# A change to a kernel

A Trainium2 kernel in raw Bass. Each change is traced through the code before it is run; then its result is given, and at the end why.

## The inputs

From the reference program:

~~~python
kernel_name = 'mk_adj_preln_d4_adj_r2_51e902'
~~~

The reference program's inputs, by name, type and shape:

~~~text
x: float32 [32, 256, 256]
adj: int32 [256, 256]
L0_gnn_W: float32 [256, 256]
L0_gnn_a_src: float32 [256]
L0_gnn_a_dst: float32 [256]
L1_gnn_W_heads: float32 [4, 256, 256]
L1_gnn_a_heads: float32 [4, 512]
L1_gnn_W_out: float32 [1024, 256]
L1_gnn_a_out: float32 [512]
L1_gnn_w1: float32 [256, 256]
L1_gnn_b1: float32 [256]
L1_gnn_w2: float32 [256, 256]
L1_gnn_b2: float32 [256]
L1_gnn_ln_gamma: float32 [256]
L1_gnn_ln_beta: float32 [256]
L2_gnn_W: float32 [256, 512]
L2_gnn_b: float32 [256]
L3_gnn_Wq: float32 [256, 256]
L3_gnn_bq: float32 [256]
L3_gnn_Wk: float32 [256, 256]
L3_gnn_bk: float32 [256]
L3_gnn_Wv: float32 [256, 256]
L3_gnn_bv: float32 [256]
L3_gnn_Wo: float32 [256, 256]
L3_gnn_bo: float32 [256]
~~~

## The kernel

This version passes the check below. Parts that the changes do not touch are left out, as marked.

~~~python
from contextlib import ExitStack
import concourse.bass as bass
from concourse import mybir
f32 = mybir.dt.float32
f32r = mybir.dt.float32r
i32 = mybir.dt.int32
ALU = mybir.AluOpType
ACT = mybir.ActivationFunctionType
AX = mybir.AxisListType
P = 128
NB, N, D = 32, 256, 256
T = N // P
K = D // P
# ... lines 14 to 20 stand in the diff
SLOPE = [0.2] + [0.01] * (H1 + 1)
GATS = 2 + H1
ROUNDS = GATS + H3
SCALE = float(DH) ** -0.5
LN0, LN1, LNF, LN2, LN3 = range(5)
NLN = 5
TURN = {LN0: 0, LN1: 1, LN2: 2, LN3: 3}
def slot_steps():
    def norm(n):
        out = [("stats", n), ("coef", n), ("norm", n)]
        return out + ([("turn", n), ("hi", n), ("lo", n)] if n in TURN else [])
    def soften(g):
        return [("dst", g), ("dmax", g), ("leak", g), ("logit", g), ("prob", g)]
# ... lines 34 to 63 left out
def build(nc, x, adj, W0, a0s, a0d, W1, a1, WO1, aO1, w1, b1, w2, b2, gam, bet, W2, b2g,
          Wq, bq, Wk, bk, Wv, bv, Wo, bo, out):
    with ExitStack() as ctx:
# ... lines 67 to 70 left out
        def per_slot(name, shape, dt=f32):
            return [sb(f"{name}{s}", shape, dt) for s in range(SLOTS)]
        def sems(name):
            return [sem(f"{name}{s}") for s in range(SLOTS)]
        ident = sb("ident", [P])
        w0h, w0l = sb("w0h", [K, D + 2], f32r), sb("w0l", [K, D + 2], f32r)
        w1h, w1l = sb("w1h", [K, H1 * D], f32r), sb("w1l", [K, H1 * D], f32r)
        a1h, a1l = sb("a1h", [K, 2 * H1], f32r), sb("a1l", [K, 2 * H1], f32r)
        wout = sb("wout", [H1 * K, D + 2])
        wup, wdown = sb("wup", [K, D]), sb("wdown", [K, D])
        w2h, w2l = sb("w2h", [K, 2 * D], f32r), sb("w2l", [K, 2 * D], f32r)
        wqh, wql = sb("wqh", [K, D], f32r), sb("wql", [K, D], f32r)
        wkh, wkl = sb("wkh", [K, D], f32r), sb("wkl", [K, D], f32r)
        wvh, wvl = sb("wvh", [K, D], f32r), sb("wvl", [K, D], f32r)
        woT = sb("woT", [K, D])
        mask = sb("mask", [T, N])
        adjT = sb("adjT", [T, N], f32r)
        deg = sb("deg", [T])
# ... lines 89 to 91 left out
        gamb, betb, bob = sb("gamb", [D]), sb("betb", [D]), sb("bob", [D])
        bcol = sb("bcol", [4 * K])
# ... lines 94 to 101 stand in the diff
        VE, NM, RS, NMR = (per_slot(n, [T]) for n in ("VE", "NM", "RS", "NMR"))
        VAL = per_slot("VAL", [T, H1 * D])
        SD = per_slot("SD", [T, 2 * H1])
# ... lines 105 to 130 stand in the diff
        set_dve, set_pool, set_pe = sem("set_dve"), sem("set_pool"), sem("set_pe")
        reducing = sem("reducing")
# ... lines 133 to 152 stand in the diff
            return [[(name, s, late, arg) for name, arg in steps] for s in group]
        def walk(eng, handlers):
# ... lines 155 to 159 left out
            with eng.Fori(0, ITERS - 1) as it:
                run(merge(tag(second, GA, 0) + tag(first, GB, 0)), it)
                run(merge(tag(first, GA, 1) + tag(second, GB, 0)), it)
            run(merge(tag(second, GA, 0) + tag(first, GB, 0)), ITERS - 1)
            run(merge(tag(second, GB, 0)), ITERS - 1)
        def wait(eng, s_, it, per_pass, n):
            eng.wait_ge(s_, it * per_pass + n)
        raw = {n: ET[0][:, 2 * j:2 * j + 2, :] for j, n in enumerate(("Wq", "Wk", "Wv", "Wo"))}
# ... lines 168 to 180 stand in the diff
                 (w2h, w2l, slice(0, D)), (w2h, w2l, slice(D, 2 * D)), (woT, None, whole)]
        TURN_SRC = [adjf[:, :, :], raw["Wq"], raw["Wk"], raw["Wv"], raw2[:, :, 0:D], raw2[:, :, D:2 * D], raw["Wo"]]
# ... lines 183 to 186 left out
        with nc.Block() as block:
            @block.sync
            def _(sp):
                def bc(v):
                    return v.partition_broadcast(P)
                g0 = [(adji, adj.rearrange("(t p) n -> p t n", p=P)),
                      (wup[:, :, :], w1.rearrange("(t p) n -> p t n", p=P)),
# ... lines 194 to 203 left out
                g3 = [(degb[:, 0, :], bc(b2g)), (degb[:, 1, :], bc(b2g)), (ffnb[:, :], bc(b2)),
                      (gamb[:, :], bc(gam)), (betb[:, :], bc(bet)), (bob[:, :], bc(bo))]
                g3 += [(brow[2 * j:2 * j + 2, :], v.rearrange("(t p) -> t p", p=P)) for j, v in enumerate((b1, bq, bk, bv))]
                for j, g in enumerate((g0, g1, g2, g3)):
                    for dst, src in g:
                        sp.dma_start(dst, src).then_inc(w_in[j], 16)
                w_counts.extend(16 * len(g) for g in (g0, g1, g2, g3))
                def rows(dram, it, s):
                    return dram[bass.ds(it * SLOTS + s, 1), :, :].rearrange("a (t p) d -> p (a t) d", p=P)
                for s in range(SLOTS):
                    sp.dma_start(X[s][:, :, :], rows(x, 0, s)).then_inc(x_in[s], 16)
                with sp.Fori(0, ITERS - 1) as it:
                    for s in range(SLOTS):
                        wait(sp, xb_up[s], it, 3, 3)
# ... lines 218 to 227 stand in the diff
            def _(pool):
                pool.memset(ident[:, :], 0.0).then_inc(set_pool, 1)
# ... lines 230 to 232 left out
                pool.affine_select(out=ident[:, :], in_=ident[:, :], compare_op=ALU.not_equal, fill=1.0,
                                   base=0, pattern=[[-1, P]], channel_multiplier=1).then_inc(set_pool, 1)
                pool.wait_ge(set_dve, SET_ALL)
                def coef(s, it, n):
                    wait(pool, stats[s], it, NLN, n + 1)
                    pool.tensor_tensor(NM[s][:, :], zero[:, :], MV[s][:, :, 0], ALU.subtract)
                    pool.tensor_scalar(VE[s][:, :], MV[s][:, :, 1], EPS, 1.0, ALU.add, ALU.mult)
                    pool.drain()
# ... lines 241 to 248 stand in the diff
                        add_bias(s, it, 2)
                def add_bias(s, it, j):
                    for t in range(T):
                        b = (betb[:, :], degb[:, t, :], bob[:, :])[j]
# ... lines 253 to 267 stand in the diff
                act.wait_ge(set_dve, SET_ALL)
                def norm(s, it, n):
                    wait(act, coef_up[s], it, NLN, n + 1)
                    f = ACT.Identity if n == LNF else ACT.Relu
                    src = Y if n == LNF else X
                    for t in range(T):
                        ins = act.activation(HN[s][:, t, :], src[s][:, t, :], f, bias=NMR[s][:, t:t + 1],
# ... lines 275 to 344 stand in the diff
            @block.vector
            def _(dve):
                count = [0]
                def mark(ins):
                    count[0] += 1
                    ins.then_inc(set_dve, 1)
                def split(hi, lo, src):
                    mark(dve.tensor_copy(hi, src))
                    dve.wait_ge(set_dve, count[0])
                    mark(dve.tensor_tensor(lo, src, hi.bitcast(f32), ALU.subtract))
                dve.wait_ge(w_in[0], w_counts[0])
                mark(dve.tensor_copy(adjf[:, :, :], adji))
# ... lines 357 to 370 left out
                for t in range(K):
                    for j in range(2):
                        dot(WA[:, t, j:j + 1], raw0[:, t, :], a0b[:, j, :])
                        for h in range(H1):
                            dot(WA1[:, t, j * H1 + h:j * H1 + h + 1], raw1[:, t, h * D:(h + 1) * D], av[:, 2 * h + j, :])
                for t in range(H1 * K):
                    for j in range(2):
                        dot(wout[:, t, D + j:D + j + 1], wout[:, t, 0:D], aOb[:, j, :])
                split(w0h[:, :, 0:D], w0l[:, :, 0:D], raw0)
                split(w0h[:, :, D:D + 2], w0l[:, :, D:D + 2], WA[:, :, :])
# ... lines 381 to 391 stand in the diff
                    elif hi is adjT:
                        mark(dve.tensor_copy(adjT[:, :, :], src))
                    else:
# ... lines 395 to 401 stand in the diff
                    if n == LN0:
                        wait(dve, x_in[s], it, 16, 16)
                    src = Y if n == LNF else X
                    for t in range(T):
                        dve.bn_stats(ST[s][:, t, :], src[s][:, t, :])
                    dve.drain()
                    for t in range(T):
                        ins = dve.bn_aggr(MV[s][:, t, :], ST[s][:, t, :])
# ... lines 410 to 429 stand in the diff
                        wait(dve, prob_up[s], it, ROUNDS, g)
# ... lines 431 to 437 stand in the diff
                    dve.drain()
                    dve.tensor_tensor(U[s][:, :], NDM[s][:, :], SD[s][:, :, h], ALU.subtract)
                    dve.drain()
                    dve.scalar_tensor_tensor(NMX[s][:, :], U[s][:, :], SLOPE[g], U[s][:, :], ALU.mult, ALU.min)
                def logit(s, it, g):
# ... lines 443 to 449 stand in the diff
                    wait(dve, prob_up[s], it, ROUNDS, r + 1)
                    ins = dve.reciprocal(RI[r % 2][s][:, :], SUM[r % 2][s][:, :])
                    if r == 0:
                        dve.drain()
                        ins = dve.tensor_tensor(RI[0][s][:, :], RI[0][s][:, :], linked[:, :], ALU.mult)
                    ins.then_inc(rinv_up[s], 1)
                def x0(s, it, _):
# ... lines 457 to 465 stand in the diff
                    if e:
# ... lines 467 to 520 stand in the diff
                def onorm(s, it, h):
                    r = GATS + h
                    rinv(s, it, r)
# ... lines 524 to 537 stand in the diff
                           "elu": elu, "eT": eT, "ysum": ysum, "x1": x1, "mlo": mlo, "self": own, "x2": x2,
                           "ks": ks, "smax": smax, "onorm": onorm, "done": finish})
            @block.tensor
            def _(pe):
                pe.wait_ge(set_pool, 4)
# ... lines 543 to 549 stand in the diff
                    if n > 2:
                        pe.wait_ge(set_dve, TURN_MARKS[n - 3])
# ... lines 552 to 563 stand in the diff
                def three(bank, stat, mov):
                    ops = [(k, a, b) for k in range(K) for a, b in ((0, 0), (0, 1), (1, 0))]
                    for n, (k, a, b) in enumerate(ops):
                        last = pe.matmul(bank, stat(a, k), mov(b, k), start=(n == 0), stop=(n == len(ops) - 1))
                    return last
                def turn(s, it, n):
# ... lines 570 to 576 stand in the diff
                    return lambda a, k: (HH, HL)[a][s][:, k, t * P:(t + 1) * P]
                def h_all(s):
                    return lambda a, k: (HH, HL)[a][s][:, k, :]
                def proj(s, it, p):
# ... lines 581 to 726 stand in the diff
_INS = ['x', 'adj', 'L0_gnn_W', 'L0_gnn_a_src', 'L0_gnn_a_dst', 'L1_gnn_W_heads', 'L1_gnn_a_heads', 'L1_gnn_W_out',
# ... lines 728 to 745 left out
~~~

## The check

Each version is built for the chip and then run in the instruction-level simulator with its race detector on. The run must end, and the outputs must be finite and agree with the reference within bounds. A version can fail by a data race, a semaphore race, a deadlock, NaN or inf, wrong values, a read of memory that it has not written, or a refusal by the build. The simulator fills memory that was never written with NaN and refuses most reads of bytes that still belong to an earlier tile.

## Change 1, to the kernel above

~~~diff
--- before.py
+++ after.py
@@ -14,7 +14,7 @@
 H1 = 4
 H3 = 8
 DH = D // H3
-SLOTS = 2
+SLOTS = 4
 ITERS = NB // SLOTS
 EPS = 1e-5
 MASKED = -1e30
@@ -94,8 +94,6 @@
         b1c, bqc, bkc, bvc = (bcol[:, K * j:K * j + K] for j in range(4))
         minus_half, zero = sb("minus_half", [T]), sb("zero", [T])
         X = per_slot("X", [T, D])
-        XB = per_slot("XB", [T, D])
-        XO = per_slot("XO", [T, D])
         HN = per_slot("HN", [T, D])
         HH, HL = per_slot("HH", [K, N], f32r), per_slot("HL", [K, N], f32r)
         ST, MV = per_slot("ST", [T, 6]), per_slot("MV", [T, 2])
@@ -105,26 +103,37 @@
         NAS = per_slot("NAS", [T, H1])
         SMX = [per_slot(f"SMX{j}_", [T]) for j in range(2)]
         NDM, U, NMX = per_slot("NDM", [T]), per_slot("U", [T]), per_slot("NMX", [T])
-        LG = [per_slot(f"LG{j}_", [T, N]) for j in range(2)]
+        LG = per_slot("LG", [T, N])
         LK = per_slot("LK", [T, N])
-        PR = [per_slot(f"PR{j}_", [T, N]) for j in range(2)]
+        PR = per_slot("PR", [T, N])
+        PT = per_slot("PT", [T, N])
         SUM = [per_slot(f"SUM{j}_", [T]) for j in range(2)]
         RI = [per_slot(f"RI{j}_", [T]) for j in range(2)]
-        PT = per_slot("PT", [T, N])
-        EX, PO, EL = per_slot("EX", [T, D]), per_slot("PO", [T, D]), per_slot("EL", [T, D])
+        EL = per_slot("EL", [T, D])
         ET = per_slot("ET", [H1 * K, N])
-        OT = per_slot("OT", [K, N])
-        F1 = per_slot("F1", [K, N])
-        Y = per_slot("Y", [T, D])
-        MH, ML = per_slot("MH", [T, D], f32r), per_slot("ML", [T, D], f32r)
+        EX, F1, Y = HN, PT, LK
+        MH, ML = HH, HL
+        XB = EL
+        OT = [v[:, 0:K, :] for v in ET]
+        XO = [v[:, K:2 * K, :] for v in ET]
+        SG = [LG, LK]
         QT = [v[:, :, 0:N] for v in VAL]
         KT = [v[:, :, N:2 * N] for v in VAL]
         VV = [v[:, :, 2 * N:3 * N] for v in VAL]
         O3 = [v[:, :, 3 * N:4 * N] for v in VAL]
         def banks(name):
             return [ctx.enter_context(nc.psum_tensor(f"{name}{s}", [P, 512], f32)) for s in range(SLOTS)]
-        turnb, probb, mm0, mm1 = banks("turnb"), banks("probb"), banks("mm0"), banks("mm1")
-        mmb = [[mm0[s], mm1[s]] for s in range(SLOTS)]
+        bankA, bankB = banks("bankA"), banks("bankB")
+        AB = [[bankA[s], bankB[s]] for s in range(SLOTS)]
+        def s_bank(s, h):
+            return AB[s][1 - h % 2]
+        def t_bank(s, h):
+            return AB[s][1 - h % 2]
+        HN_BANK = {LN0: 0, LN1: 1, LN2: 0, LN3: 1}
+        def dst_bank(s, g):
+            return AB[s][1 if g == 1 else 0]
+        def m_bank(s, h):
+            return AB[s][h % 2]
         def two(ap):
             return ap[:, :].rearrange("p (t n) -> p t n", t=2)
         w_in = [sem(f"w_in{j}") for j in range(4)]
@@ -133,20 +142,18 @@
         x_in, stored = sems("x_in"), sems("stored")
         stats, coef_up, normed = sems("stats"), sems("coef_up"), sems("normed")
         turned, hi_up, lo_up = sems("turned"), sems("hi_up"), sems("lo_up")
-        proj_up, vals_up, sdp_up, sd_up = sems("proj_up"), sems("vals_up"), sems("sdp_up"), sems("sd_up")
-        dst_up, dmax_up, nmx_up, leak_up, logit_up = (sems(n) for n in
-                                                      ("dst_up", "dmax_up", "nmx_up", "leak_up", "logit_up"))
+        dst_up, dmax_up, leak_up, logit_up = (sems(n) for n in ("dst_up", "dmax_up", "leak_up", "logit_up"))
         prob_up, pturned, pvals_up, mixed = sems("prob_up"), sems("pturned"), sems("pvals_up"), sems("mixed")
-        rinv_up = sems("rinv_up")
+        rinv_up, score_up, smax_up, o_up = sems("rinv_up"), sems("score_up"), sems("smax_up"), sems("o_up")
         expo_up, elu_up, eturned, eT_up = sems("expo_up"), sems("elu_up"), sems("eturned"), sems("eT_up")
-        x_up, xb_up = sems("x_up"), sems("xb_up")
-        up_up, relu_up, down_up, gb_up, gain_up = (sems(n) for n in
-                                                   ("up_up", "relu_up", "down_up", "gb_up", "gain_up"))
-        msg_up, mhi_up, mlo_up, self_up, nbr_up = (sems(n) for n in
-                                                   ("msg_up", "mhi_up", "mlo_up", "self_up", "nbr_up"))
-        qkv_up, qs_up, ks_up, vs_up = sems("qkv_up"), sems("qs_up"), sems("ks_up"), sems("vs_up")
-        score_up, smax_up, o_up = sems("score_up"), sems("smax_up"), sems("o_up")
-        oturned, oT_up, wo_up, done = sems("oturned"), sems("oT_up"), sems("wo_up"), sems("done")
+        xb_up, side_up, done = sems("xb_up"), sems("side_up"), sems("done")
+        product = sems("product")
+        moved = sems("moved")
+        taken = sems("taken")
+        PROJ0, PROJ1, PARTS, PROJ5, UP, DOWN, MSG, NBR, Q, KEY, V, WO = 1, 2, 6, 7, 8, 9, 10, 11, 12, 13, 14, 15
+        PRODUCTS = 15
+        M_VAL0, M_VAL1, M_VAL5, M_RELU, M_MSG, M_Q, M_V, M_O, MOVES = 1, 2, 6, 7, 8, 9, 10, 11, 11
+        T_SD0, T_SD1, T_SD5, T_MSG, T_OWN, T_KEY, TAKES = 1, 2, 3, 4, 5, 6, 6
         first, second = slot_steps()
         GA, GB = list(range(SLOTS // 2)), list(range(SLOTS // 2, SLOTS))
         def tag(steps, group, late):
@@ -168,13 +175,13 @@
         raw2 = VAL[0][:, 0:2, 0:2 * D]
         raw0 = VAL[0][:, :, 2 * D:3 * D]
         raw1 = VAL[1][:, :, :]
-        adji = PR[0][0][:, :, :].bitcast(i32)
-        adjf = PR[1][0]
+        adji = PR[0][:, :, :].bitcast(i32)
+        adjf = PR[1]
         av = ET[1]
         junk = LK[0]
         brow = LK[1][:, 0, 0:P]
-        a0b = PO[0]
-        aOb = PO[1]
+        a0b = EL[0]
+        aOb = EL[1]
         WA, WA1 = sb("WA", [K, 2]), sb("WA1", [K, 2 * H1])
         whole = slice(0, D)
         TURNS = [(adjT, None, whole), (wqh, wql, whole), (wkh, wkl, whole), (wvh, wvl, whole),
@@ -218,10 +225,10 @@
                         wait(sp, normed[s], it, NLN, NLN)
                         sp.dma_start(X[s][:, :, :], rows(x, it + 1, s)).then_inc(x_in[s], 16)
                         wait(sp, done[s], it, 1, 1)
-                        sp.dma_start(rows(out, it, s), XO[s][:, :, :]).then_inc(stored[s], 16)
+                        sp.dma_start(rows(out, it, s), XO[s]).then_inc(stored[s], 16)
                 for s in range(SLOTS):
                     wait(sp, done[s], ITERS - 1, 1, 1)
-                    sp.dma_start(rows(out, ITERS - 1, s), XO[s][:, :, :]).then_inc(stored[s], 16)
+                    sp.dma_start(rows(out, ITERS - 1, s), XO[s]).then_inc(stored[s], 16)
                 for s in range(SLOTS):
                     sp.wait_ge(stored[s], 16 * ITERS + 1)
             @block.gpsimd
@@ -241,8 +248,6 @@
                     pool.tensor_tensor(RS[s][:, :], VE[s][:, :], minus_half[:, :], ALU.pow)
                     pool.drain()
                     pool.tensor_tensor(NMR[s][:, :], NM[s][:, :], RS[s][:, :], ALU.mult).then_inc(coef_up[s], 1)
-                    if n == LN1:
-                        add_bias(s, it, 0)
                     if n == LN2:
                         add_bias(s, it, 1)
                     if n == LN3:
@@ -253,15 +258,16 @@
                         ins = pool.tensor_tensor(XB[s][:, t, :], X[s][:, t, :], b, ALU.add)
                     ins.then_inc(xb_up[s], 1)
                 def gb(s, it, _):
-                    wait(pool, eT_up[s], it, H1 + 1, H1 + 1)
+                    wait(pool, eturned[s], it, H1 + 1, H1 + 1)
                     for t in range(T):
                         ins = pool.tensor_tensor(EL[s][:, t, :], EL[s][:, t, :], ffnb[:, :], ALU.add)
-                    ins.then_inc(gb_up[s], 1)
+                    ins.then_inc(side_up[s], 1)
                 def gain(s, it, _):
                     wait(pool, normed[s], it, NLN, LNF + 1)
                     for t in range(T):
                         ins = pool.tensor_tensor(Y[s][:, t, :], HN[s][:, t, :], gamb[:, :], ALU.mult)
-                    ins.then_inc(gain_up[s], 1)
+                    ins.then_inc(side_up[s], 1)
+                    add_bias(s, it, 0)
                 walk(pool, {"coef": coef, "up": gb, "gain": gain})
             @block.scalar
             def _(act):
@@ -275,70 +281,71 @@
                                              scale=RS[s][:, t:t + 1])
                     ins.then_inc(normed[s], 1)
                 def hi(s, it, n):
-                    wait(act, turned[s], it, 4, TURN[n] + 1)
-                    act.activation(HH[s][:, :, :], two(turnb[s]), ACT.Copy).then_inc(hi_up[s], 1)
+                    wait(act, turned[s], it, 5, TURN[n] + 1)
+                    act.activation(HH[s][:, :, :], two(AB[s][HN_BANK[n]]), ACT.Copy).then_inc(hi_up[s], 1)
                 def vals(s, it, p):
-                    wait(act, proj_up[s], it, 6, p + 1)
+                    wait(act, product[s], it, PRODUCTS, PROJ5 if p == 5 else PROJ0 + p)
                     if p in (0, 5):
                         for t in range(T):
-                            ins = act.activation(VAL[s][:, t, 0:D], mmb[s][t][:, 0:D], ACT.Copy)
+                            ins = act.activation(VAL[s][:, t, 0:D], AB[s][t][:, 0:D], ACT.Copy)
                     else:
                         t, c = (p - 1) // 2, (p - 1) % 2
-                        ins = act.activation(VAL[s][:, t, c * 512:(c + 1) * 512], mmb[s][(p - 1) % 2][:, :], ACT.Copy)
-                    ins.then_inc(vals_up[s], 1)
+                        ins = act.activation(VAL[s][:, t, c * 512:(c + 1) * 512], AB[s][(p - 1) % 2][:, :], ACT.Copy)
+                    ins.then_inc(moved[s], 1)
                 def leak(s, it, g):
                     wait(act, dmax_up[s], it, GATS, g + 1)
                     h = g - 1 if 1 <= g <= H1 else 0
                     for t in range(T):
-                        ins = act.activation(LK[s][:, t, :], LG[0][s][:, t, :], ACT.Identity,
+                        ins = act.activation(LK[s][:, t, :], LG[s][:, t, :], ACT.Identity,
                                              bias=NAS[s][:, t, h:h + 1], scale=SLOPE[g])
                     ins.then_inc(leak_up[s], 1)
                 def prob(s, it, g):
                     wait(act, logit_up[s], it, GATS, g + 1)
                     for t in range(T):
-                        ins = act.activation(PR[g % 2][s][:, t, :], LG[0][s][:, t, :], ACT.Exp,
+                        ins = act.activation(PR[s][:, t, :], LG[s][:, t, :], ACT.Exp,
                                              bias=NMX[s][:, t:t + 1], scale=-1.0, accum_out=SUM[g % 2][s][:, t:t + 1])
                     ins.then_inc(prob_up[s], 1)
                 def sprob(s, it, h):
                     wait(act, smax_up[s], it, H3, h + 1)
                     r = GATS + h
                     for t in range(T):
-                        ins = act.activation(PR[r % 2][s][:, t, :], LG[h % 2][s][:, t, :], ACT.Exp,
+                        ins = act.activation(PR[s][:, t, :], SG[h % 2][s][:, t, :], ACT.Exp,
                                              bias=SMX[h % 2][s][:, t:t + 1], scale=-1.0,
                                              accum_out=SUM[r % 2][s][:, t:t + 1])
                     ins.then_inc(prob_up[s], 1)
                 def pvals(s, it, r):
                     wait(act, pturned[s], it, ROUNDS, r + 1)
-                    act.activation(PT[s][:, :, :], two(probb[s]), ACT.Copy).then_inc(pvals_up[s], 1)
+                    bank = bankB[s] if r < GATS else t_bank(s, r - GATS)
+                    act.activation(PT[s][:, :, :], two(bank), ACT.Copy).then_inc(pvals_up[s], 1)
                 def expo(s, it, e):
                     wait(act, rinv_up[s], it, ROUNDS, e + 2)
                     wait(act, mixed[s], it, ROUNDS, e + 2)
                     g = e + 1
                     for t in range(T):
-                        ins = act.activation(EX[s][:, t, :], mmb[s][g % 2][:, t * D:(t + 1) * D], ACT.Exp,
+                        ins = act.activation(EX[s][:, t, :], bankA[s][:, t * D:(t + 1) * D], ACT.Exp,
                                              scale=RI[g % 2][s][:, t:t + 1])
                     ins.then_inc(expo_up[s], 1)
                 def relu(s, it, _):
-                    wait(act, up_up[s], it, 1, 1)
+                    wait(act, product[s], it, PRODUCTS, UP)
                     for t in range(K):
-                        ins = act.activation(F1[s][:, t, :], mm0[s][:, t * N:(t + 1) * N], ACT.Relu, bias=b1c[:, t:t + 1])
-                    ins.then_inc(relu_up[s], 1)
+                        ins = act.activation(F1[s][:, t, :], bankA[s][:, t * N:(t + 1) * N], ACT.Relu, bias=b1c[:, t:t + 1])
+                    ins.then_inc(moved[s], 1)
                 def mhi(s, it, _):
-                    wait(act, msg_up[s], it, 1, 1)
-                    for t in range(T):
-                        ins = act.activation(MH[s][:, t, :], mmb[s][t][:, D:2 * D], ACT.Copy)
-                    ins.then_inc(mhi_up[s], 1)
+                    wait(act, product[s], it, PRODUCTS, MSG)
+                    for t in range(T):
+                        ins = act.activation(MH[s][:, t, :], AB[s][t][:, D:2 * D], ACT.Copy)
+                    ins.then_inc(moved[s], 1)
                 def qs(s, it, _):
-                    wait(act, qkv_up[s], it, 3, 1)
+                    wait(act, product[s], it, PRODUCTS, Q)
                     for t in range(K):
-                        ins = act.activation(QT[s][:, t, :], mm0[s][:, t * N:(t + 1) * N], ACT.Identity, bias=bqc[:, t:t + 1])
-                    ins.then_inc(qs_up[s], 1)
+                        ins = act.activation(QT[s][:, t, :], bankA[s][:, t * N:(t + 1) * N], ACT.Identity, bias=bqc[:, t:t + 1])
+                    ins.then_inc(moved[s], 1)
                 def vs(s, it, _):
-                    wait(act, qkv_up[s], it, 3, 3)
-                    act.activation(VV[s], two(probb[s]), ACT.Copy).then_inc(vs_up[s], 1)
+                    wait(act, product[s], it, PRODUCTS, V)
+                    act.activation(VV[s], two(bankA[s]), ACT.Copy).then_inc(moved[s], 1)
                 def oT(s, it, _):
-                    wait(act, oturned[s], it, 1, 1)
-                    act.activation(OT[s][:, :, :], two(probb[s]), ACT.Copy).then_inc(oT_up[s], 1)
+                    wait(act, turned[s], it, 5, 5)
+                    act.activation(OT[s], two(bankA[s]), ACT.Copy).then_inc(moved[s], 1)
                 walk(act, {"norm": norm, "hi": hi, "vals": vals, "leak": leak, "prob": prob, "sprob": sprob,
                            "pvals": pvals, "spvals": lambda s, it, h: pvals(s, it, GATS + h), "expo": expo,
                            "relu": relu, "mhi": mhi, "qs": qs, "vs": vs, "oT": oT})
@@ -381,11 +388,11 @@
                 split(w1h[:, :, :], w1l[:, :, :], raw1)
                 split(a1h[:, :, :], a1l[:, :, :], WA1[:, :, :])
                 dve.wait_ge(set_pe, 1)
-                mark(dve.tensor_copy(bcol[:, :], probb[0][:, 0:4 * K]))
+                mark(dve.tensor_copy(bcol[:, :], bankB[0][:, 0:4 * K]))
                 n = 0
                 for hi, lo, cols in TURNS:
                     n += 1
-                    src = two(turnb[n % 2])
+                    src = two(bankA[n % 2])
                     dve.wait_ge(set_pe, n + 1)
                     if hi is woT:
                         mark(dve.tensor_copy(woT[:, :, :], src))
@@ -395,7 +402,7 @@
                         split(hi[:, :, cols], lo[:, :, cols], src)
                     turn_marks.append(count[0])
                 dve.wait_ge(set_pe, n + 2)
-                mark(dve.tensor_tensor(bob[:, :], mm0[0][:, 0:D], bob[:, :], ALU.add))
+                mark(dve.tensor_tensor(bob[:, :], bankB[1][:, 0:D], bob[:, :], ALU.add))
                 assert count[0] == SET_ALL, count
                 assert turn_marks == TURN_MARKS, turn_marks
                 def stats_(s, it, n):
@@ -410,20 +417,20 @@
                     ins.then_inc(stats[s], 1)
                 def lo(s, it, n):
                     wait(dve, hi_up[s], it, 4, TURN[n] + 1)
-                    dve.tensor_tensor(HL[s][:, :, :], two(turnb[s]), HH[s][:, :, :].bitcast(f32),
+                    dve.tensor_tensor(HL[s][:, :, :], two(AB[s][HN_BANK[n]]), HH[s][:, :, :].bitcast(f32),
                                       ALU.subtract).then_inc(lo_up[s], 1)
                 def sd(s, it, l):
                     heads = H1 if l == 1 else 1
                     if l == 1:
-                        wait(dve, sdp_up[s], it, 1, 1)
-                        dve.tensor_copy(SD[s][:, :, :], turnb[s][:, 0:4 * H1].rearrange("p (t n) -> p t n", t=T))
+                        wait(dve, product[s], it, PRODUCTS, PARTS)
+                        dve.tensor_copy(SD[s][:, :, :], bankA[s][:, 0:4 * H1].rearrange("p (t n) -> p t n", t=T))
                     else:
-                        wait(dve, vals_up[s], it, 6, 6 if l else 1)
+                        wait(dve, moved[s], it, MOVES, M_VAL5 if l else M_VAL0)
                         for t in range(T):
-                            dve.tensor_copy(SD[s][:, t, 0:2], mmb[s][t][:, D:D + 2])
+                            dve.tensor_copy(SD[s][:, t, 0:2], AB[s][t][:, D:D + 2])
                     dve.drain()
                     dve.tensor_scalar(NAS[s][:, :, 0:heads], SD[s][:, :, 0:heads], -SLOPE[l], None,
-                                      ALU.mult).then_inc(sd_up[s], 1)
+                                      ALU.mult).then_inc(taken[s], 1)
                 def dmax(s, it, g):
                     wait(dve, dst_up[s], it, GATS, g + 1)
                     if g:
@@ -431,7 +438,7 @@
                     h = g - 1 if 1 <= g <= H1 else 0
                     dve.sem_inc(reducing, 1)
                     for t in range(T):
-                        ins = dve.tensor_tensor_reduce(out=LG[0][s][:, t, :], in0=turnb[s][:, 0:N], in1=mask[:, t, :],
+                        ins = dve.tensor_tensor_reduce(out=LG[s][:, t, :], in0=dst_bank(s, g)[:, 0:N], in1=mask[:, t, :],
                                                        scale=-1.0, scalar=3.0e38, op0=ALU.add, op1=ALU.min,
                                                        accum_out=NDM[s][:, t:t + 1])
                     ins.then_inc(dmax_up[s], 1)
@@ -443,7 +450,7 @@
                     wait(dve, leak_up[s], it, GATS, g + 1)
                     h = g - 1 if 1 <= g <= H1 else 0
                     for t in range(T):
-                        ins = dve.scalar_tensor_tensor(LG[0][s][:, t, :], LG[0][s][:, t, :], SD[s][:, t, h:h + 1],
+                        ins = dve.scalar_tensor_tensor(LG[s][:, t, :], LG[s][:, t, :], SD[s][:, t, h:h + 1],
                                                        LK[s][:, t, :], ALU.subtract, ALU.min)
                     ins.then_inc(logit_up[s], 1)
                 def rinv(s, it, r):
@@ -457,9 +464,8 @@
                     dve.drain()
                     wait(dve, mixed[s], it, ROUNDS, 1)
                     for t in range(T):
-                        ins = dve.scalar_tensor_tensor(X[s][:, t, :], mm0[s][:, t * D:(t + 1) * D], RI[0][s][:, t:t + 1],
+                        ins = dve.scalar_tensor_tensor(X[s][:, t, :], bankA[s][:, t * D:(t + 1) * D], RI[0][s][:, t:t + 1],
                                                        X[s][:, t, :], ALU.mult, ALU.add)
-                    ins.then_inc(x_up[s], 1)
                     dve.drain()
                 def elu(s, it, e):
                     g = e + 1
@@ -467,54 +473,54 @@
                         wait(dve, eturned[s], it, H1 + 1, e)
                     wait(dve, expo_up[s], it, H1 + 1, e + 1)
                     for t in range(T):
-                        dve.tensor_scalar(PO[s][:, t, :], mmb[s][g % 2][:, t * D:(t + 1) * D], RI[g % 2][s][:, t:t + 1],
+                        dve.tensor_scalar(EL[s][:, t, :], bankA[s][:, t * D:(t + 1) * D], RI[g % 2][s][:, t:t + 1],
                                           0.0, ALU.mult, ALU.max)
                     dve.drain()
-                    dve.scalar_tensor_tensor(EL[s][:, :, :], EX[s][:, :, :], 1.0, PO[s][:, :, :], ALU.min,
+                    dve.scalar_tensor_tensor(EL[s][:, :, :], EX[s][:, :, :], 1.0, EL[s][:, :, :], ALU.min,
                                              ALU.add).then_inc(elu_up[s], 1)
                 def eT(s, it, e):
                     wait(dve, eturned[s], it, H1 + 1, e + 1)
-                    dst = OT[s][:, :, :] if e == H1 else ET[s][:, 2 * e:2 * e + 2, :]
-                    dve.tensor_scalar(dst, two(turnb[s]), -1.0, None, ALU.add).then_inc(eT_up[s], 1)
+                    dst = OT[s] if e == H1 else ET[s][:, 2 * e:2 * e + 2, :]
+                    dve.tensor_scalar(dst, two(bankB[s]), -1.0, None, ALU.add).then_inc(eT_up[s], 1)
                 def ysum(s, it, _):
-                    wait(dve, gb_up[s], it, 1, 1)
-                    wait(dve, down_up[s], it, 1, 1)
-                    dve.tensor_tensor(Y[s][:, :, :], two(mm1[s]), EL[s][:, :, :], ALU.add)
+                    wait(dve, side_up[s], it, 2, 1)
+                    wait(dve, product[s], it, PRODUCTS, DOWN)
+                    dve.tensor_tensor(Y[s][:, :, :], two(bankB[s]), EL[s][:, :, :], ALU.add)
                     dve.drain()
                 def x1(s, it, _):
                     wait(dve, xb_up[s], it, 3, 1)
-                    wait(dve, gain_up[s], it, 1, 1)
-                    dve.tensor_tensor(X[s][:, :, :], Y[s][:, :, :], XB[s][:, :, :], ALU.add).then_inc(x_up[s], 1)
+                    wait(dve, side_up[s], it, 2, 2)
+                    dve.tensor_tensor(X[s][:, :, :], Y[s][:, :, :], XB[s][:, :, :], ALU.add)
                     dve.drain()
                 def mlo(s, it, _):
-                    wait(dve, mhi_up[s], it, 1, 1)
-                    for t in range(T):
-                        ins = dve.tensor_tensor(ML[s][:, t, :], mmb[s][t][:, D:2 * D], MH[s][:, t, :].bitcast(f32),
+                    wait(dve, moved[s], it, MOVES, M_MSG)
+                    for t in range(T):
+                        ins = dve.tensor_tensor(ML[s][:, t, :], AB[s][t][:, D:2 * D], MH[s][:, t, :].bitcast(f32),
                                                 ALU.subtract)
-                    ins.then_inc(mlo_up[s], 1)
+                    ins.then_inc(taken[s], 1)
                 def own(s, it, _):
                     wait(dve, xb_up[s], it, 3, 2)
                     for t in range(T):
-                        ins = dve.scalar_tensor_tensor(X[s][:, t, :], mmb[s][t][:, 0:D], deg[:, t:t + 1],
+                        ins = dve.scalar_tensor_tensor(X[s][:, t, :], AB[s][t][:, 0:D], deg[:, t:t + 1],
                                                        XB[s][:, t, :], ALU.mult, ALU.add)
-                    ins.then_inc(self_up[s], 1)
+                    ins.then_inc(taken[s], 1)
                     dve.drain()
                 def x2(s, it, _):
-                    wait(dve, nbr_up[s], it, 1, 1)
-                    dve.tensor_tensor(X[s][:, :, :], two(probb[s]), X[s][:, :, :], ALU.add).then_inc(x_up[s], 1)
+                    wait(dve, product[s], it, PRODUCTS, NBR)
+                    dve.tensor_tensor(X[s][:, :, :], two(bankA[s]), X[s][:, :, :], ALU.add)
                     dve.drain()
                 def ks(s, it, _):
-                    wait(dve, qkv_up[s], it, 3, 2)
+                    wait(dve, product[s], it, PRODUCTS, KEY)
                     for t in range(K):
-                        ins = dve.tensor_scalar(KT[s][:, t, :], mm1[s][:, t * N:(t + 1) * N], bkc[:, t:t + 1], None, ALU.add)
-                    ins.then_inc(ks_up[s], 1)
+                        ins = dve.tensor_scalar(KT[s][:, t, :], bankB[s][:, t * N:(t + 1) * N], bkc[:, t:t + 1], None, ALU.add)
+                    ins.then_inc(taken[s], 1)
                 def smax(s, it, h):
                     wait(dve, score_up[s], it, H3, h + 1)
                     if h >= 2:
                         wait(dve, prob_up[s], it, ROUNDS, GATS + h - 1)
                     dve.sem_inc(reducing, 1)
                     for t in range(T):
-                        ins = dve.tensor_tensor_reduce(out=LG[h % 2][s][:, t, :], in0=mmb[s][h % 2][:, t * N:(t + 1) * N],
+                        ins = dve.tensor_tensor_reduce(out=SG[h % 2][s][:, t, :], in0=s_bank(s, h)[:, t * N:(t + 1) * N],
                                                        in1=mask[:, t, :], scale=-SCALE, scalar=3.0e38, op0=ALU.add,
                                                        op1=ALU.min, accum_out=SMX[h % 2][s][:, t:t + 1])
                     ins.then_inc(smax_up[s], 1)
@@ -524,14 +530,14 @@
                     dve.drain()
                     wait(dve, mixed[s], it, ROUNDS, r + 1)
                     for t in range(T):
-                        ins = dve.tensor_scalar(O3[s][:, t, h * DH:(h + 1) * DH], turnb[s][:, t * DH:(t + 1) * DH],
+                        ins = dve.tensor_scalar(O3[s][:, t, h * DH:(h + 1) * DH], m_bank(s, h)[:, t * DH:(t + 1) * DH],
                                                 RI[r % 2][s][:, t:t + 1], None, ALU.mult)
                     ins.then_inc(o_up[s], 1)
                 def finish(s, it, _):
                     wait(dve, xb_up[s], it, 3, 3)
                     dve.wait_ge(stored[s], it * 16 + 1)
-                    wait(dve, wo_up[s], it, 1, 1)
-                    dve.tensor_tensor(XO[s][:, :, :], two(mm0[s]), XB[s][:, :, :], ALU.add).then_inc(done[s], 1)
+                    wait(dve, product[s], it, PRODUCTS, WO)
+                    dve.tensor_tensor(XO[s], two(bankB[s]), XB[s][:, :, :], ALU.add).then_inc(done[s], 1)
                 for s in range(SLOTS):
                     dve.sem_inc(stored[s], 1)
                 walk(dve, {"stats": stats_, "lo": lo, "sd": sd, "dmax": dmax, "logit": logit, "pvals": rinv, "x0": x0,
@@ -543,7 +549,7 @@
                 pe.wait_ge(w_in[2], w_counts[2])
                 pe.wait_ge(set_dve, 1)
                 pe.wait_ge(w_in[3], w_counts[3])
-                pe.transpose(probb[0][:, 0:4 * K], brow[0:4 * K, :], ident[0:4 * K, 0:4 * K]).then_inc(set_pe, 1)
+                pe.transpose(bankB[0][:, 0:4 * K], brow[0:4 * K, :], ident[0:4 * K, 0:4 * K]).then_inc(set_pe, 1)
                 n = 0
                 for hi, lo, cols in TURNS:
                     n += 1
@@ -552,12 +558,12 @@
                     for k in range(K):
                         for t in range(2):
                             src = TURN_SRC[n - 1][:, t, k * P:(k + 1) * P]
-                            last = pe.transpose(turnb[n % 2][:, k * 256 + t * P:k * 256 + (t + 1) * P], src, ident[:, :])
+                            last = pe.transpose(bankA[n % 2][:, k * 256 + t * P:k * 256 + (t + 1) * P], src, ident[:, :])
                     last.then_inc(set_pe, 1)
                 pe.wait_ge(set_dve, SET_ALL - 1)
                 pe.wait_ge(w_in[3], w_counts[3])
                 for k in range(K):
-                    last = pe.matmul(mm0[0][:, 0:D], bvc[:, k:k + 1].to_broadcast([P, P]), woT[:, k, :],
+                    last = pe.matmul(bankB[1][:, 0:D], bvc[:, k:k + 1].to_broadcast([P, P]), woT[:, k, :],
                                      start=(k == 0), stop=(k == K - 1))
                 last.then_inc(set_pe, 1)
                 pe.wait_ge(set_dve, SET_ALL)
@@ -570,7 +576,7 @@
                     wait(pe, normed[s], it, NLN, n + 1)
                     for k in range(K):
                         for t in range(T):
-                            last = pe.transpose(turnb[s][:, k * N + t * P:k * N + (t + 1) * P],
+                            last = pe.transpose(AB[s][HN_BANK[n]][:, k * N + t * P:k * N + (t + 1) * P],
                                                 HN[s][:, t, k * P:(k + 1) * P], ident[:, :])
                     last.then_inc(turned[s], 1)
                 def h_tile(s, t):
@@ -581,146 +587,150 @@
                     if p == 0:
                         wait(pe, lo_up[s], it, 4, 1)
                         for t in range(T):
-                            last = three(mmb[s][t][:, 0:D + 2], h_tile(s, t), lambda b, k: (w0h, w0l)[b][:, k, :])
+                            last = three(AB[s][t][:, 0:D + 2], h_tile(s, t), lambda b, k: (w0h, w0l)[b][:, k, :])
                     elif p == 5:
                         wait(pe, eT_up[s], it, H1 + 1, H1)
                         for t in range(T):
                             for k in range(H1 * K):
-                                last = pe.matmul(mmb[s][t][:, 0:D + 2], ET[s][:, k, t * P:(t + 1) * P], wout[:, k, :],
+                                last = pe.matmul(AB[s][t][:, 0:D + 2], ET[s][:, k, t * P:(t + 1) * P], wout[:, k, :],
                                                  start=(k == 0), stop=(k == H1 * K - 1))
                     else:
                         if p == 1:
                             wait(pe, lo_up[s], it, 4, 2)
                         if p > 2:
-                            wait(pe, vals_up[s], it, 6, p - 1)
+                            wait(pe, moved[s], it, MOVES, M_VAL1 + p - 3)
                         t, c = (p - 1) // 2, (p - 1) % 2
-                        last = three(mmb[s][(p - 1) % 2][:, :], h_tile(s, t),
+                        last = three(AB[s][(p - 1) % 2][:, :], h_tile(s, t),
                                      lambda b, k: (w1h, w1l)[b][:, k, c * 512:(c + 1) * 512])
-                    last.then_inc(proj_up[s], 1)
+                    last.then_inc(product[s], 1)
                 def sdp(s, it, _):
-                    for t in range(T):
-                        last = three(turnb[s][:, t * 2 * H1:(t + 1) * 2 * H1], h_tile(s, t),
+                    wait(pe, moved[s], it, MOVES, M_VAL1 + 2)
+                    for t in range(T):
+                        last = three(bankA[s][:, t * 2 * H1:(t + 1) * 2 * H1], h_tile(s, t),
                                      lambda b, k: (a1h, a1l)[b][:, k, :])
-                    last.then_inc(sdp_up[s], 1)
+                    last.then_inc(product[s], 1)
                 def dst(s, it, g):
-                    wait(pe, sd_up[s], it, 3, 1 if g == 0 else 3 if g == 5 else 2)
-                    if 2 <= g <= H1:
-                        wait(pe, dmax_up[s], it, GATS, g)
+                    wait(pe, taken[s], it, TAKES, T_SD0 if g == 0 else T_SD5 if g == 5 else T_SD1)
+                    if g == 1:
+                        wait(pe, moved[s], it, MOVES, M_VAL1 + 3)
                     if 3 <= g <= H1:
-                        wait(pe, eT_up[s], it, H1 + 1, g - 2)
+                        wait(pe, elu_up[s], it, H1 + 1, g - 2)
                     c = H1 + g - 1 if 1 <= g <= H1 else 1
                     for t in range(T):
-                        last = pe.transpose(turnb[s][:, t * P:(t + 1) * P], SD[s][:, t, c:c + 1].to_broadcast([P, P]),
+                        last = pe.transpose(dst_bank(s, g)[:, t * P:(t + 1) * P], SD[s][:, t, c:c + 1].to_broadcast([P, P]),
                                             ident[:, :])
                     last.then_inc(dst_up[s], 1)
                 def pturn(s, it, r):
                     wait(pe, prob_up[s], it, ROUNDS, r + 1)
-                    if r:
-                        wait(pe, pvals_up[s], it, ROUNDS, r)
+                    bank = bankB[s] if r < GATS else t_bank(s, r - GATS)
+                    if 2 <= r <= H1:
+                        wait(pe, eT_up[s], it, H1 + 1, r - 1)
+                    if r > GATS:
+                        wait(pe, o_up[s], it, H3, r - GATS)
                     for j in range(T):
                         for t in range(T):
-                            last = pe.transpose(probb[s][:, j * N + t * P:j * N + (t + 1) * P],
-                                                PR[r % 2][s][:, t, j * P:(j + 1) * P], ident[:, :])
+                            last = pe.transpose(bank[:, j * N + t * P:j * N + (t + 1) * P],
+                                                PR[s][:, t, j * P:(j + 1) * P], ident[:, :])
                     last.then_inc(pturned[s], 1)
                 def mix(s, it, g):
                     wait(pe, pvals_up[s], it, ROUNDS, g + 1)
-                    if g >= 3 and g <= H1:
-                        wait(pe, elu_up[s], it, H1 + 1, g - 2)
+                    if 1 <= g < H1:
+                        wait(pe, dmax_up[s], it, GATS, g + 2)
+                    if g == H1:
+                        wait(pe, elu_up[s], it, H1 + 1, g - 1)
                     h = g - 1 if 1 <= g <= H1 else 0
                     for t in range(T):
                         for j in range(T):
-                            last = pe.matmul(mmb[s][g % 2][:, t * D:(t + 1) * D], PT[s][:, j, t * P:(t + 1) * P],
+                            last = pe.matmul(bankA[s][:, t * D:(t + 1) * D], PT[s][:, j, t * P:(t + 1) * P],
                                              VAL[s][:, j, h * D:(h + 1) * D], start=(j == 0), stop=(j == T - 1))
                     last.then_inc(mixed[s], 1)
                 def eturn(s, it, e):
                     wait(pe, elu_up[s], it, H1 + 1, e + 1)
-                    if e + 2 <= H1:
-                        wait(pe, dmax_up[s], it, GATS, e + 3)
                     for k in range(K):
                         for t in range(T):
-                            last = pe.transpose(turnb[s][:, k * N + t * P:k * N + (t + 1) * P],
+                            last = pe.transpose(bankB[s][:, k * N + t * P:k * N + (t + 1) * P],
                                                 EL[s][:, t, k * P:(k + 1) * P], ident[:, :])
                     last.then_inc(eturned[s], 1)
                 def up(s, it, _):
                     wait(pe, eT_up[s], it, H1 + 1, H1 + 1)
                     for t in range(K):
                         for k in range(K):
-                            last = pe.matmul(mm0[s][:, t * N:(t + 1) * N], wup[:, k, t * P:(t + 1) * P], OT[s][:, k, :],
+                            last = pe.matmul(bankA[s][:, t * N:(t + 1) * N], wup[:, k, t * P:(t + 1) * P], OT[s][:, k, :],
                                              start=(k == 0), stop=(k == K - 1))
-                    last.then_inc(up_up[s], 1)
+                    last.then_inc(product[s], 1)
                 def down(s, it, _):
-                    wait(pe, relu_up[s], it, 1, 1)
+                    wait(pe, moved[s], it, MOVES, M_RELU)
                     for t in range(T):
                         for k in range(K):
-                            last = pe.matmul(mm1[s][:, t * D:(t + 1) * D], F1[s][:, k, t * P:(t + 1) * P], wdown[:, k, :],
+                            last = pe.matmul(bankB[s][:, t * D:(t + 1) * D], F1[s][:, k, t * P:(t + 1) * P], wdown[:, k, :],
                                              start=(k == 0), stop=(k == K - 1))
-                    last.then_inc(down_up[s], 1)
+                    last.then_inc(product[s], 1)
                 def msg(s, it, _):
                     wait(pe, lo_up[s], it, 4, 3)
                     for t in range(T):
-                        last = three(mmb[s][t][:, :], h_tile(s, t), lambda b, k: (w2h, w2l)[b][:, k, :])
-                    last.then_inc(msg_up[s], 1)
+                        last = three(AB[s][t][:, :], h_tile(s, t), lambda b, k: (w2h, w2l)[b][:, k, :])
+                    last.then_inc(product[s], 1)
                 def nbr(s, it, _):
-                    wait(pe, mlo_up[s], it, 1, 1)
+                    wait(pe, taken[s], it, TAKES, T_OWN)
                     for t in range(T):
                         ops = [(j, m) for j in range(T) for m in (MH, ML)]
                         for n, (j, m) in enumerate(ops):
-                            last = pe.matmul(probb[s][:, t * D:(t + 1) * D], adjT[:, j, t * P:(t + 1) * P], m[s][:, j, :],
+                            last = pe.matmul(bankA[s][:, t * D:(t + 1) * D], adjT[:, j, t * P:(t + 1) * P], m[s][:, j, :],
                                              start=(n == 0), stop=(n == len(ops) - 1))
-                    last.then_inc(nbr_up[s], 1)
+                    last.then_inc(product[s], 1)
                 def q(s, it, _):
                     wait(pe, lo_up[s], it, 4, 4)
                     for t in range(K):
-                        last = three(mm0[s][:, t * N:(t + 1) * N],
+                        last = three(bankA[s][:, t * N:(t + 1) * N],
                                      lambda a, k: (wqh, wql)[a][:, k, t * P:(t + 1) * P], h_all(s))
-                    last.then_inc(qkv_up[s], 1)
+                    last.then_inc(product[s], 1)
                 def k_(s, it, _):
                     for t in range(K):
-                        last = three(mm1[s][:, t * N:(t + 1) * N],
+                        last = three(bankB[s][:, t * N:(t + 1) * N],
                                      lambda a, k: (wkh, wkl)[a][:, k, t * P:(t + 1) * P], h_all(s))
-                    last.then_inc(qkv_up[s], 1)
+                    last.then_inc(product[s], 1)
                 def v(s, it, _):
-                    for t in range(T):
-                        last = three(probb[s][:, t * D:(t + 1) * D], h_tile(s, t), lambda b, k: (wvh, wvl)[b][:, k, :])
-                    last.then_inc(qkv_up[s], 1)
+                    wait(pe, moved[s], it, MOVES, M_Q)
+                    for t in range(T):
+                        last = three(bankA[s][:, t * D:(t + 1) * D], h_tile(s, t), lambda b, k: (wvh, wvl)[b][:, k, :])
+                    last.then_inc(product[s], 1)
                 def score(s, it, h):
-                    if h < 2:
-                        wait(pe, qs_up[s], it, 1, 1)
-                        wait(pe, ks_up[s], it, 1, 1)
+                    if h == 0:
+                        wait(pe, taken[s], it, TAKES, T_KEY)
+                    elif h == 1:
+                        wait(pe, moved[s], it, MOVES, M_V)
                     else:
-                        wait(pe, smax_up[s], it, H3, h - 1)
+                        wait(pe, pvals_up[s], it, ROUNDS, GATS + h - 1)
                     o, r = (h * DH) // P, (h * DH) % P
                     for t in range(T):
-                        last = pe.matmul(mmb[s][h % 2][:, t * N:(t + 1) * N], QT[s][r:r + DH, o, t * P:(t + 1) * P],
+                        last = pe.matmul(s_bank(s, h)[:, t * N:(t + 1) * N], QT[s][r:r + DH, o, t * P:(t + 1) * P],
                                          KT[s][r:r + DH, o, :], start=True, stop=True)
                     last.then_inc(score_up[s], 1)
                 def spturn(s, it, h):
-                    if h == 0:
-                        wait(pe, vs_up[s], it, 1, 1)
                     pturn(s, it, GATS + h)
                 def smix(s, it, h):
                     wait(pe, pvals_up[s], it, ROUNDS, GATS + h + 1)
-                    if h:
-                        wait(pe, o_up[s], it, H3, h)
+                    if h + 1 < H3:
+                        wait(pe, smax_up[s], it, H3, h + 2)
                     for t in range(T):
                         for j in range(T):
-                            last = pe.matmul(turnb[s][:, t * DH:(t + 1) * DH], PT[s][:, j, t * P:(t + 1) * P],
+                            last = pe.matmul(m_bank(s, h)[:, t * DH:(t + 1) * DH], PT[s][:, j, t * P:(t + 1) * P],
                                              VV[s][:, j, h * DH:(h + 1) * DH], start=(j == 0), stop=(j == T - 1))
                     last.then_inc(mixed[s], 1)
                 def oturn(s, it, _):
                     wait(pe, o_up[s], it, H3, H3)
                     for k in range(K):
                         for t in range(T):
-                            last = pe.transpose(probb[s][:, k * N + t * P:k * N + (t + 1) * P],
+                            last = pe.transpose(bankA[s][:, k * N + t * P:k * N + (t + 1) * P],
                                                 O3[s][:, t, k * P:(k + 1) * P], ident[:, :])
-                    last.then_inc(oturned[s], 1)
+                    last.then_inc(turned[s], 1)
                 def wo(s, it, _):
-                    wait(pe, oT_up[s], it, 1, 1)
+                    wait(pe, moved[s], it, MOVES, M_O)
                     for t in range(T):
                         for k in range(K):
-                            last = pe.matmul(mm0[s][:, t * D:(t + 1) * D], OT[s][:, k, t * P:(t + 1) * P], woT[:, k, :],
+                            last = pe.matmul(bankB[s][:, t * D:(t + 1) * D], OT[s][:, k, t * P:(t + 1) * P], woT[:, k, :],
                                              start=(k == 0), stop=(k == K - 1))
-                    last.then_inc(wo_up[s], 1)
+                    last.then_inc(product[s], 1)
                 walk(pe, {"turn": turn, "proj": proj, "sdp": sdp, "dst": dst, "pturn": pturn, "mix": mix,
                           "eturn": eturn, "up": up, "down": down, "msg": msg, "nbr": nbr, "q": q, "k": k_, "v": v,
                           "score": score, "spturn": spturn, "smix": smix, "oturn": oturn, "wo": wo})
~~~

### Trace

1. The diff, in order.
 - `SLOTS` goes 2 → 4, so ITERS = 8 and GA = [0,1], GB = [2,3].
 - Own XB, XO, PO, OT, F1, Y, MH, ML and EX buffers go. They become aliases: `EX, F1, Y = HN, PT, LK`, `MH, ML = HH, HL`, `XB = EL`, `OT` = ET rows 0:2, `XO` = ET rows 2:4. LG and PR lose their second buffers, and `SG = [LG, LK]`.
 - PSUM: four bank families become bankA and bankB, with helpers s_bank, t_bank, m_bank, dst_bank and HN_BANK.
 - Semaphores: many merge into product, moved and taken. turned counts 5 per pass.
 - Setup: PR[0], PR[1], EL[0], EL[1] and the banks are renamed.
 - sync: the store reads the new XO.
 - gpsimd: add_bias 0 moves into gain, and gb waits on eturned.
 - scalar, vector, tensor: waits and banks are rewritten.

2. Space. Per slot the large tiles are X, HN, HH, HL, LG, LK, PR, PT and EL at 2048 B, plus VAL and ET at 8192 B: 34816 B, or 139264 B for four. Small per-slot tiles come to about 264 B, so 1056 B. The printed constants are about 66400 B (w1 16384, wq/wk/wv 12288, wout 8256, w2 8192, w0 4128, the rest small, with degb and ffnb taken as 2048 and 1024). The sum is about 206720 B. The Trainium skill's SBUF page gives about 208 KiB usable, 212992 B. It fits by a few KiB, with the omitted allocation lines able to hold only small items.

3. PSUM is two families × four slots × 2 KiB = 8 banks, exactly all. Semaphores: 30 names × 4 = 120, plus 4 w_in, three set and reducing = 128, below the 256 on the core, of which some are reserved.

4. Setup. adji is PR[0] and adjf is PR[1], distinct tiles as before. Turns use bankA[0] and bankA[1] with the same `n % 2` on both engines. bcol uses bankB[0] and bob bankB[1] on both sides. Closed.

5. Counter numbering. Products per pass are p0 = 1, p1..p4 = 2..5, sdp 6, p5 7, up 8, down 9, msg 10, nbr 11, q 12, k 13, v 14, wo 15, matching the constants. Moves: vals 0..5 fill 1, 2..5, 6, then relu 7, mhi 8, qs 9, vs 10, oT 11. Takes: three sd, then mlo, own, ks. Each counter has one producing engine, so one wait value means one increment, given that program order (slot_steps is partly left out). `side_up`: gb gives 1, gain gives 2, both pool.

6. GAT banks. sdp writes bankA after `M_VAL1 + 2` = 4, which is vals(3) leaving bankA. dst(1) writes bankB after moved 5, vals(4). dst(2) writes bankA after T_SD1. mix(1) waits dmax_up 3, so dmax(2) has read bankA. dst(3) waits elu_up 1, so the product of mix(1) has been read. mix(2) then waits dmax_up 4. mix(4) waits elu_up 3. pturn(2) waits eT_up 1, and bankB is free by then. Could that hang if eturn(0) followed pturn(2) on the PE queue? The omitted slot_steps lines decide; nothing printed shows such an order.

7. Single PR. prob(g+1) overwrites what pturn(g) reads, and its printed waits lead only to prob(g). It is ordered if pvals(g), which waits on pturned, comes earlier on the scalar queue. The deciding step order is left out, so no verdict rests on it.

8. Attention banks. score(0) is on bankB after T_KEY; score(1) is on bankA after M_V. smix(0) on bankA waits smax_up 2. spturn(1) on bankA waits o_up 1. score(2) on bankB waits pvals_up GATS + 1, so spvals(0) has read it. At the end smix(7) is on bankB, oturn goes to bankA after o_up 8, and wo to bankB. Closed.

9. Aliases in sequence. mhi overwrites HH only after product MSG, so msg has stopped reading it. relu overwrites PT after the chain mix(5) → expo → elu → eturn → eT → up. gain writes Y after normed LNF. Its add_bias writes EL after ysum read it (ysum → stats → coef → norm → gain), and x1 waits both `xb_up` 1 and `side_up` 2. add_bias 1 follows stats(LN2), hence x1. elu in place writes EL after `wait(dve, eturned[s], it, H1 + 1, e)`. All close.

10. OT in ET rows 0:2. eT(4) writes there after mix(5), which depends on proj(5) having read ET. oT writes there after up has read it. In the next pass eT(0) follows wo, because finish waited product WO on the vector engine. Closed.

11. XO in ET rows 2:4. finish writes XO[s], increments done[s], and sync then issues `sp.dma_start(rows(out, it, s), XO[s]).then_inc(stored[s], 16)`. Who next writes those bytes? `dst = OT[s] if e == H1 else ET[s][:, 2 * e:2 * e + 2, :]` with e = 1 writes ET[s][:, 2:4, :] in the following pass. Is that write held until the store has finished reading?

12. Pass 0, slot 3. finish waits `stored[s], it * 16 + 1` = 1, which the initial sem_inc gives. It writes XO[3], done[3] = 1, and sync issues the store, which brings stored[3] to 17 on completion. In pass 1, eT(1) waits only eturned = 1·5 + 2. The next wait on stored[3] for 17 is in finish of pass 1, long after eT(1). eturned comes from the PE via elu, none of which waits on stored. The same gap recurs through pass 7 against pass 6's store.

13. Does another path order them? X[3] for pass 1 is loaded before the store of pass 0 in the sync loop: the load's line precedes `wait(sp, done[s], it, 1, 1)`. So x_in[3] = 32 says nothing about that store. Loads of other slots carry x_in of their own. The next load for any slot after slot 3's store waits on normed of pass 1 and feeds pass 2. Besides, the Trainium skill's DMA page says completion is not FIFO per issuing engine and only the full increment means the data landed. No path exists from the store's completion to eT(1).

14. The old code kept XO apart, so finish's wait on stored guarded its only writer. The alias adds writers, eT(1) among them, without that wait. Also, proj(5) reads all of ET after eT(3); it only reads, so it adds nothing.

15. Remaining accesses. turn of the next pass on bankA comes after wo on the PE queue, and wo had waited M_O, so oT has read bankA. proj(0) writes bankB after lo_up, whose producer is behind finish on the vector queue. v on bankA waits M_Q. No engine gets a forbidden operand: the pool operands stay in SBUF.

16. Weighing. Space, banks and counters come out consistent. The order of prob against pvals cannot be seen. The one fault that printed lines establish is the DMA read of ET[3] rows 2:4 against the vector write in eT(1) of the next pass, unordered on every schedule although widely separated in time. A detector that works by ordering would report it from the second pass on. The forecast is a data race; a pass remains possible if only accesses overlapping in time are reported.

Verdict before the run: it fails with a data race (chance of passing: 27 in 100).

### Result

The version failed with a data race.

~~~text
RaceCondition: Single-core race (core 0)
WRITE(ET1) without proper synchronization with prior op READ(ET1) that updates stored1 to 17, but this WRITE only waited on stored1 >= 0. The prior op is SDMA packets on HWDGE queue of SP (qSPDynamicHW) engines 0,1,2,3,4,5,6,7,8,9,10,11,12,13,14,15 (#43 on engine 0).
Prior Instruction I-140 :  SP DMACopy out=[dt.float32@out_dram_set:R[SP_tmp_138][[256, 128], [32768, 2], [1, 256]], R64[SP_bcreg1_lo:SP_bcreg1_hi]] in=[dt.float32@ET1_set+512:[[2048, 128], [256, 2], [1, 256]], R64[SP_bcreg1_lo:SP_bcreg1_hi]] queue=qSPDynamicHW mode=Copy oob_is_err=True cce_op=AluOpType.bypass single_packet=False ant_dge_precooked=True  update:S[stored1]+=16
Current Instruction I-3592 : DVE TensorScalarPtr wait:S[eturned1]>=R[DVE_tmp_3566] out=[dt.float32@ET1_set+512:[[2048, 128], [1, 512]]] in=[dt.float32@bankB1_set:[[512, 128], [1, 512]], -1] op0=AluOpType.add reverse0=False op1=AluOpType.bypass reverse1=False apply_transpose=False is_tensor_scalar_addr=False is_scalar_tensor_tensor=False is_tensor_tensor_scan=False negate_second_output=False  update:S[eT_up1]++1
~~~

## Trying a fix

Steps 11 to 13 found this: READ(ET1) by I-140 is the slot 1 store bringing stored1 to 17, and WRITE(ET1) by I-3592 is eT(1) of pass 1, waiting only on eturned1. The repair must make eT(1) wait for the full stored count, `it * 16 + 1`.

~~~diff
--- before.py
+++ after.py
@@ -481,4 +481,6 @@
                 def eT(s, it, e):
                     wait(dve, eturned[s], it, H1 + 1, e + 1)
+                    if e == 1:
+                        dve.wait_ge(stored[s], it * 16 + 1)
                     dst = OT[s] if e == H1 else ET[s][:, 2 * e:2 * e + 2, :]
                     dve.tensor_scalar(dst, two(bankB[s]), -1.0, None, ALU.add).then_inc(eT_up[s], 1)
~~~

The count is 1 in pass 0, given by the initial increment, and 17 in pass 1, so each eT(1) follows the previous store. That store needs only `done` steps earlier on the vector queue, so no deadlock is expected. The next store's increments follow finish, hence this wait. A later cross-pass alias race could remain hidden, and the left-out step order cannot be checked, but slot 1 passed through pass 0 without a report. Chance of passing: 88 in 100.

The patched version passed the check.

The run confirms that a wait for `it * 16 + 1` before `eT(1)` clears the report. The patched version was not run on a chip. The patch cures the fault, but the vector queue may now stand at `eT(1)` until the store ends. The same wait in `finish` has become redundant. The forecast's "needs only `done` steps" is false: sync also waits on `xb_up` and `normed` first.

## Why change 1 failed

A compute engine's write is safe after a DMA's reads when it is ordered after a wait for the DMA's full completion count: a smaller count does not show that all of the DMA's engines are done, by the Trainium skill's DMA page. In the earlier kernel XO was its own buffer and `finish` its only writer, so the wait there was enough.

On a chip the store could be overwritten while being read, but it has rounds g = 0 to 2 of the next pass to finish in, so harm is possible and not run.

The trace in hindsight. The forecast was right, and steps 11 to 13 decided it. They traced slot 3; the message names slot 1, with the same count.

Step 14 overstates "The alias adds writers, eT(1) among them": in the passes `eT(1)` is the only writer added, since OT covers rows 0:2. Step 1 counts PO among the buffers that become aliases, but it gets none: `elu` uses EL in its place. Step 7 is too general: for prob(5) the printed waits do reach past pturn(4), through T_SD5, vals(5), proj(5), `eT_up` 4 and mix(4).

Steps 6 and 7 left doubts resting on the omitted step order (a hang at `pturn(2)`, the single PR). Steps 5 and 15 also lean on that order. The repair touches neither doubt, and the patched version passed, which settles them for the checker only.

To carry over. When an output buffer becomes an alias of a work buffer, find the first writers of those bytes after the store and check that each, not just the old writer, is ordered after a wait for the store's full completion count, its own or an earlier one that leads to it.
